# Reordering of the TensorE and VectorE work inside the software-pipelined attention iteration

A Trainium2 kernel in raw Bass, reviewed for correctness before it was run.

## The reference

~~~python
import numpy as np
import jax
import jax.numpy as jnp
def _softmax(x, axis=-1):
    return jax.nn.softmax(x, axis=axis)
def _gelu(x):
    return jax.nn.gelu(x, approximate=True)
def _silu(x):
    return jax.nn.silu(x)
def _sigmoid(x):
    return jax.nn.sigmoid(x)
def _layernorm(x, axis=-1, eps=1e-05):
    m = jnp.mean(x, axis=axis, keepdims=True)
    v = jnp.var(x, axis=axis, keepdims=True)
    return (x - m) / jnp.sqrt(v + eps)
def _scatter_add(tgt, idx, src, axis=0):
    return tgt.at[idx].add(src)
def _segment_sum(src, seg, n):
    return jax.ops.segment_sum(src, seg, n)
kernel_name = 'mk_adaln_attn_ffn_d1_seqx_r4_bd2cd5'
def setup_inputs(seed: int=0):
    np.random.seed(seed)
    _w = jnp.asarray
    def _rec_inputs():
        import jax
        import jax.numpy as jnp
        _rk = jax.random.key(seed)
        x = -7.109e-05 + 0.9999 * jax.random.normal(jax.random.fold_in(_rk, 1), (16, 256, 256), jnp.float32)
        _lenS = 256 - jax.random.randint(jax.random.fold_in(_rk, 7), (16,), 0, max(1, 256 // 4) + 1, jnp.int32)
        _lenS2 = 256 - jax.random.randint(jax.random.fold_in(_rk, 8), (16,), 0, max(1, 256 // 4) + 1, jnp.int32)
        itok_B_0_8 = jax.random.randint(jax.random.fold_in(_rk, 11), (16,), 0, 9, jnp.int32)
        itok_B_0_15 = jax.random.randint(jax.random.fold_in(_rk, 12), (16,), 0, 16, jnp.int32)
        return (x, itok_B_0_8, itok_B_0_15)
    x, itok_B_0_8, itok_B_0_15 = _rec_inputs()
    def _L0_cond_setup():
        import jax, jax.numpy as jnp
        import numpy as np
        LN_EPS = 1e-05
        key = jax.random.key(seed)
        ks = jax.random.split(key, 8)
        B, S, H, A, L = (32, 512, 256, 64, 10)
        return {'hidden_states': jax.random.normal(ks[0], (B, S, H), dtype=jnp.float32), 'language_ids': jax.random.randint(ks[1], (B,), 0, L, dtype=jnp.int64), 'W1': jax.random.normal(ks[2], (L, H, A), dtype=jnp.float32) * (1.0 / np.sqrt(H)), 'b1': jnp.zeros((L, A), dtype=jnp.float32), 'W2': jax.random.normal(ks[3], (L, A, H), dtype=jnp.float32) * (1.0 / np.sqrt(A)), 'b2': jnp.zeros((L, H), dtype=jnp.float32), 'gamma': jnp.ones((L, H), dtype=jnp.float32), 'beta': jnp.zeros((L, H), dtype=jnp.float32)}
    _L0_cond_all = _L0_cond_setup()
    _L0_cond_in = {k: v for k, v in _L0_cond_all.items() if k in ('W1', 'b1', 'W2', 'b2', 'gamma', 'beta')}
    del _L0_cond_all
    def _L0_attn_setup():
        import jax, jax.numpy as jnp
        import numpy as np
        import math
        B, T, WIDTH, NUM_HEADS, WINDOW = (2, 512, 256, 16, 256)
        HEAD_DIM = WIDTH // NUM_HEADS
        _MIN_LOGITS_VALUE = -1e+30
        key = jax.random.key(seed)
        k1, k2, k3, k4, k5 = jax.random.split(key, 5)
        std = math.sqrt(1.0 / WIDTH)
        x = jax.random.normal(k1, (B, T, WIDTH), dtype=jnp.float32)
        segment_pos = jnp.tile(jnp.arange(T, dtype=jnp.int32)[None, :], (B, 1))
        Wq = jax.random.normal(k2, (WIDTH, WIDTH), dtype=jnp.float32) * std
        Wk = jax.random.normal(k3, (HEAD_DIM, WIDTH), dtype=jnp.float32) * std
        Wv = jax.random.normal(k4, (HEAD_DIM, WIDTH), dtype=jnp.float32) * std
        Wf = jax.random.normal(k5, (WIDTH, WIDTH), dtype=jnp.float32) * std
        bf = jnp.zeros((WIDTH,), dtype=jnp.float32)
        return {'x': x, 'segment_pos': segment_pos, 'Wq': Wq, 'Wk': Wk, 'Wv': Wv, 'Wf': Wf, 'bf': bf}
    _L0_attn_all = _L0_attn_setup()
    _L0_attn_in = {k: v for k, v in _L0_attn_all.items() if k in ('segment_pos', 'Wq', 'Wk', 'Wv', 'Wf', 'bf')}
    del _L0_attn_all
    def _L0_cond2_setup():
        import jax, jax.numpy as jnp
        import numpy as np
        B, N, DIM = (32, 256, 256)
        HID = 1024
        PART = 64
        OUT = 256
        SHARED = OUT - PART
        E = 16
        key = jax.random.key(seed)
        ks = jax.random.split(key, 8)
        s = 0.02
        return {'x': jax.random.normal(ks[0], (B, N, DIM), dtype=jnp.float32), 'indices': jax.random.randint(ks[1], (B,), 0, E, dtype=jnp.int64), 'fc1_w': jax.random.normal(ks[2], (HID, DIM), dtype=jnp.float32) * s, 'fc1_b': jnp.zeros((HID,), dtype=jnp.float32), 'fc2_w': jax.random.normal(ks[3], (SHARED, HID), dtype=jnp.float32) * s, 'fc2_b': jnp.zeros((SHARED,), dtype=jnp.float32), 'experts_w': jax.random.normal(ks[4], (E, PART, HID), dtype=jnp.float32) * s, 'experts_b': jnp.zeros((E, PART), dtype=jnp.float32)}
    _L0_cond2_all = _L0_cond2_setup()
    _L0_cond2_in = {k: v for k, v in _L0_cond2_all.items() if k in ('fc1_w', 'fc1_b', 'fc2_w', 'fc2_b', 'experts_w', 'experts_b')}
    del _L0_cond2_all
    def _L0_ffn_setup():
        import jax, jax.numpy as jnp
        import numpy as np
        D_IN, D_HID = (256, 1024)
        def _ternary(key, shape):
            return jax.random.randint(key, shape, -1, 2).astype(jnp.float32)
        def _tlin(x, w, s):
            return jnp.einsum('bsi,oi->bso', x, w) * s
        key = jax.random.key(seed)
        ks = jax.random.split(key, 12)
        inv = lambda fan: 1.0 / np.sqrt(fan).astype(np.float32)
        return {'x': jax.random.normal(ks[0], (4, 512, D_IN), dtype=jnp.float32), 'w1_w': _ternary(ks[1], (D_HID, D_IN)), 'w1_s': jax.random.uniform(ks[2], (D_HID,), dtype=jnp.float32) * inv(D_IN), 'w2_w': _ternary(ks[3], (D_HID, D_IN)), 'w2_s': jax.random.uniform(ks[4], (D_HID,), dtype=jnp.float32) * inv(D_IN), 'h1_w': _ternary(ks[5], (D_HID, D_HID)), 'h1_s': jax.random.uniform(ks[6], (D_HID,), dtype=jnp.float32) * inv(D_HID), 'h2_w': _ternary(ks[7], (D_HID, D_HID)), 'h2_s': jax.random.uniform(ks[8], (D_HID,), dtype=jnp.float32) * inv(D_HID), 'w3_w': _ternary(ks[9], (D_IN, D_HID)), 'w3_s': jax.random.uniform(ks[10], (D_IN,), dtype=jnp.float32) * inv(D_HID)}
    _L0_ffn_all = _L0_ffn_setup()
    _L0_ffn_in = {k: v for k, v in _L0_ffn_all.items() if k in ('w1_w', 'w1_s', 'w2_w', 'w2_s', 'h1_w', 'h1_s', 'h2_w', 'h2_s', 'w3_w', 'w3_s')}
    del _L0_ffn_all
    return {'x': x, 'itok_B_0_8': itok_B_0_8, 'itok_B_0_15': itok_B_0_15, 'L0_cond_W1': _L0_cond_in['W1'], 'L0_cond_b1': _L0_cond_in['b1'], 'L0_cond_W2': _L0_cond_in['W2'], 'L0_cond_b2': _L0_cond_in['b2'], 'L0_cond_gamma': _L0_cond_in['gamma'], 'L0_cond_beta': _L0_cond_in['beta'], 'L0_attn_segment_pos': _L0_attn_in['segment_pos'], 'L0_attn_Wq': _L0_attn_in['Wq'], 'L0_attn_Wk': _L0_attn_in['Wk'], 'L0_attn_Wv': _L0_attn_in['Wv'], 'L0_attn_Wf': _L0_attn_in['Wf'], 'L0_attn_bf': _L0_attn_in['bf'], 'L0_cond2_fc1_w': _L0_cond2_in['fc1_w'], 'L0_cond2_fc1_b': _L0_cond2_in['fc1_b'], 'L0_cond2_fc2_w': _L0_cond2_in['fc2_w'], 'L0_cond2_fc2_b': _L0_cond2_in['fc2_b'], 'L0_cond2_experts_w': _L0_cond2_in['experts_w'], 'L0_cond2_experts_b': _L0_cond2_in['experts_b'], 'L0_ffn_w1_w': _L0_ffn_in['w1_w'], 'L0_ffn_w1_s': _L0_ffn_in['w1_s'], 'L0_ffn_w2_w': _L0_ffn_in['w2_w'], 'L0_ffn_w2_s': _L0_ffn_in['w2_s'], 'L0_ffn_h1_w': _L0_ffn_in['h1_w'], 'L0_ffn_h1_s': _L0_ffn_in['h1_s'], 'L0_ffn_h2_w': _L0_ffn_in['h2_w'], 'L0_ffn_h2_s': _L0_ffn_in['h2_s'], 'L0_ffn_w3_w': _L0_ffn_in['w3_w'], 'L0_ffn_w3_s': _L0_ffn_in['w3_s']}
def reference(x, itok_B_0_8, itok_B_0_15, L0_cond_W1, L0_cond_b1, L0_cond_W2, L0_cond_b2, L0_cond_gamma, L0_cond_beta, L0_attn_segment_pos, L0_attn_Wq, L0_attn_Wk, L0_attn_Wv, L0_attn_Wf, L0_attn_bf, L0_cond2_fc1_w, L0_cond2_fc1_b, L0_cond2_fc2_w, L0_cond2_fc2_b, L0_cond2_experts_w, L0_cond2_experts_b, L0_ffn_w1_w, L0_ffn_w1_s, L0_ffn_w2_w, L0_ffn_w2_s, L0_ffn_h1_w, L0_ffn_h1_s, L0_ffn_h2_w, L0_ffn_h2_s, L0_ffn_w3_w, L0_ffn_w3_s):
    import jax
    import jax.numpy as jnp
    def _L0_cond_ref(hidden_states, language_ids, W1, b1, W2, b2, gamma, beta):
        import jax, jax.numpy as jnp
        import numpy as np
        LN_EPS = 1e-05
        w1 = W1[language_ids]
        w2 = W2[language_ids]
        h = jnp.einsum('bsh,bha->bsa', hidden_states, w1) + b1[language_ids][:, None, :]
        h = jax.nn.relu(h)
        adapted = jnp.einsum('bsa,bah->bsh', h, w2) + b2[language_ids][:, None, :]
        x = hidden_states + adapted
        mean = jnp.mean(x, axis=-1, keepdims=True)
        var = jnp.mean(jnp.square(x - mean), axis=-1, keepdims=True)
        normed = (x - mean) * jax.lax.rsqrt(var + LN_EPS)
        return normed * gamma[language_ids][:, None, :] + beta[language_ids][:, None, :]
    def _L0_attn_ref(x, segment_pos, Wq, Wk, Wv, Wf, bf):
        import jax, jax.numpy as jnp
        import numpy as np
        import math
        B, T, WIDTH, NUM_HEADS, WINDOW = (2, 512, 256, 16, 256)
        HEAD_DIM = WIDTH // NUM_HEADS
        _MIN_LOGITS_VALUE = -1e+30
        b, t, _ = x.shape
        q = (x @ Wq.T).reshape(b, t, NUM_HEADS, HEAD_DIM)
        k = x @ Wk.T
        v = x @ Wv.T
        scale = 1.0 / math.sqrt(HEAD_DIM)
        logits = jnp.einsum('btnh,bsh->bnts', q, k) * scale
        pos = jnp.arange(t)
        q_pos = pos[:, None]
        k_pos = pos[None, :]
        mask = (q_pos >= k_pos) & (q_pos <= k_pos + WINDOW)
        masked = jnp.where(mask[None, None, :, :], logits, _MIN_LOGITS_VALUE)
        probs = jax.nn.softmax(masked.astype(jnp.float32), axis=-1).astype(logits.dtype)
        out = jnp.einsum('bnts,bsh->btnh', probs, v).reshape(b, t, WIDTH)
        return out @ Wf.T + bf
    def _L0_cond2_ref(x, indices, fc1_w, fc1_b, fc2_w, fc2_b, experts_w, experts_b):
        import jax, jax.numpy as jnp
        import numpy as np
        B, N, DIM = (32, 256, 256)
        HID = 1024
        PART = 64
        OUT = 256
        SHARED = OUT - PART
        E = 16
        h = jax.nn.gelu(jnp.einsum('bnd,hd->bnh', x, fc1_w) + fc1_b, approximate=False)
        shared = jnp.einsum('bnh,sh->bns', h, fc2_w) + fc2_b
        We = experts_w[indices]
        be = experts_b[indices]
        expert_x = jnp.einsum('bnh,bph->bnp', h, We) + be[:, None, :]
        return jnp.concatenate([shared, expert_x], axis=-1)
    def _L0_ffn_ref(x, w1_w, w1_s, w2_w, w2_s, h1_w, h1_s, h2_w, h2_s, w3_w, w3_s):
        import jax, jax.numpy as jnp
        import numpy as np
        D_IN, D_HID = (256, 1024)
        def _ternary(key, shape):
            return jax.random.randint(key, shape, -1, 2).astype(jnp.float32)
        def _tlin(x, w, s):
            return jnp.einsum('bsi,oi->bso', x, w) * s
        h = jax.nn.silu(_tlin(x, w1_w, w1_s)) * _tlin(x, w2_w, w2_s)
        h = jax.nn.gelu(_tlin(h, h1_w, h1_s), approximate=False)
        h = jax.nn.gelu(_tlin(h, h2_w, h2_s), approximate=False)
        return _tlin(h, w3_w, w3_s)
    x = x + _L0_attn_ref(_L0_cond_ref(x, itok_B_0_8, L0_cond_W1, L0_cond_b1, L0_cond_W2, L0_cond_b2, L0_cond_gamma, L0_cond_beta), L0_attn_segment_pos, L0_attn_Wq, L0_attn_Wk, L0_attn_Wv, L0_attn_Wf, L0_attn_bf)
    x = x + _L0_ffn_ref(_L0_cond2_ref(x, itok_B_0_15, L0_cond2_fc1_w, L0_cond2_fc1_b, L0_cond2_fc2_w, L0_cond2_fc2_b, L0_cond2_experts_w, L0_cond2_experts_b), L0_ffn_w1_w, L0_ffn_w1_s, L0_ffn_w2_w, L0_ffn_w2_s, L0_ffn_h1_w, L0_ffn_h1_s, L0_ffn_h2_w, L0_ffn_h2_s, L0_ffn_w3_w, L0_ffn_w3_s)
    return x
_drawn_inputs = setup_inputs
def setup_inputs(seed=0):
    import zlib
    import numpy as np
    out = dict(_drawn_inputs(seed))
    spreads = {'L0_cond_b1': (0.0, 0.1),
     'L0_cond_b2': (0.0, 0.1),
     'L0_cond_gamma': (1.0, 0.2),
     'L0_cond_beta': (0.0, 0.1),
     'L0_attn_bf': (0.0, 0.1),
     'L0_cond2_fc1_b': (0.0, 0.1),
     'L0_cond2_fc2_b': (0.0, 0.1),
     'L0_cond2_experts_b': (0.0, 0.1)}
    factors = {}
    for name, (base, spread) in spreads.items():
        noise = np.random.default_rng([zlib.crc32(name.encode()), seed]).standard_normal(out[name].shape)
        drawn = base * np.exp(spread * noise) if base else spread * noise
        out[name] = jnp.asarray(drawn.astype(out[name].dtype))
    for name, factor in factors.items():
        out[name] = (out[name] * factor).astype(out[name].dtype)
    return out
~~~

## The kernel before

This version passed the check below.

Parts that the change does not touch are left out, as marked.

~~~python
from contextlib import ExitStack
import numpy as np
import concourse.bass as bass
from concourse import mybir
F32 = mybir.dt.float32
F32R = mybir.dt.float32r
BF16 = mybir.dt.bfloat16
I32 = mybir.dt.int32
U32 = mybir.dt.uint32
ALU = mybir.AluOpType
ACT = mybir.ActivationFunctionType
AX = mybir.AxisListType
P = 128
B, T, D = 16, 256, 256
KD = D // P
NT = T // P
TOK = B * T
L, A = 10, 64
NH, HD = 16, 16
NP = NH // 2
SLOT = 64
MAX_ROW = 3 * HD
HID = 1024
KH = HID // P
E, PART = 16, 64
SHARED = D - PART
EPS = 1e-5
QSCALE = HD ** -0.5
HEAD = 1
HEAD_STARTED = "xa_split expert_split y_ready yc_split out_ready unit_mm prod_ready act_ready y_stored x1_stored x1_out c_act out_stored".split()
TW = 512
TILES = TOK // TW
BT = TW // T
# ... lines 34 to 38 left out
FFN_COLS = W3_AT + KH * D
LATE = (2, 5)
C_UNITS = 4 * KH + KD
FILLS = 6
UNITS = 2 * FILLS
SHARE = FFN_COLS // B
CHECK = FFN_COLS // TILES
def max_fill(f):
    return (0, 4 * f, 4) if f < 2 else (1, 2 * (f - 2), 2)
def score_fill(f):
    if f in LATE:
        return 4 * LATE.index(f), 4, P, P
    return 2 * [0, 1, None, 2, 3][f], 2, 0, 0
def build(nc, x_t, x_tok, lang, expert, cond_w1, cond_w2, cond_vec, w_qv, w_k, w_f, b_f, ident_d, mask_d, key_row_d,
          fc1_w, fc1_b, fc2_w, fc2_b, exp_w, exp_b, ffn_d, ffn_s, out_t):
    ctx = ExitStack()
    with ctx:
        def sb(name, shape, dt=F32, where=ctx):
            return where.enter_context(nc.sbuf_tensor(name, shape, dt))
        def sem(name):
            return ctx.enter_context(nc.semaphore(name))
        banks = [ctx.enter_context(nc.psum_tensor(f"bank{i}", [P, 512], F32)) for i in range(8)]
        ring, side, max_bank, score_bank = banks[0:2], banks[2:4], banks[4:6], banks[6:8]
        ffn_scratch = nc.dram_tensor("ffn_scratch", (P, FFN_COLS), F32).ap()
        x1_scratch = nc.dram_tensor("x1_scratch", (P, KD, TOK), F32).ap()
        y_scratch = nc.dram_tensor("y_scratch", (P, KD, TOK), F32).ap()
# ... lines 65 to 175 left out
        def _(sp):
            def load_front(n):
                l = sp.value_load(lang[0:1, bass.ds(n, 1)], min_val=0, max_val=L - 1)
                if not is_first(n):
                    sp.wait_ge(s["adapted_mm"], n)
                sp.dma_start(xt[:, :, :], x_t[:, :, bass.ds(n * T, T)]).then_inc(s["front_loaded"], 16)
                sp.dma_start(w1c[:, :, :], cond_w1[bass.ds(l, 1)].rearrange("a p k h -> p (a k) h")).then_inc(s["front_loaded"], 16)
                sp.dma_start(w2c[:, :], cond_w2[bass.ds(l, 1)].rearrange("a p h -> p (a h)")).then_inc(s["front_loaded"], 16)
                if not is_first(n):
                    sp.wait_ge(s["u_out"], n)
                    sp.wait_ge(s["norm_t_out"], n)
# ... lines 187 to 189 left out
            def load_resid(b):
                if not is_first(b):
                    sp.wait_ge(s["x1_out"], HEAD + KD * b)
                sp.dma_start(resid[:, :, :], x_t[:, :, bass.ds(b * T, T)]).then_inc(s["resid_loaded"], 16)
# ... lines 194 to 269 left out
            def cond2_tile(t, more):
                if not is_first(t):
                    sp.wait_ge(s["expert_split"], HEAD + BT * t)
                    sp.wait_ge(s["y_ready"], HEAD + (1 + BT) * t)
                    settle(sp, "sp_settled")
                load_expert(t)
                if more:
                    load_x(t + 1)
                else:
                    sp.wait_ge(s["xa_split"], HEAD + TILES)
                    sp.wait_ge(s["y_stored"], HEAD + 16)
# ... lines 281 to 291 left out
            def ffn_tile(t, more):
                if not is_first(t):
                    sp.wait_ge(s["out_ready"], HEAD + KD * t)
                sp.dma_start(resid2[:, :, :], x1_scratch[:, :, bass.ds(t * TW, TW)]).then_inc(s["resid2_loaded"], 16)
# ... lines 296 to 304 left out
        def _(pool):
# ... lines 306 to 337 left out
            def causal(b, f):
                pool.wait_ge(s["exp_done"], UNITS * b + 2 * f + 2)
                settle(pool, "pool_settled")
                first = score_fill(f)[0]
                v = p1[:, first // 4] if f in LATE else p0[:, first // 2]
                v = v.rearrange("p a c t -> p (a c) t")[:, :, 0:P]
                nc.gpsimd.affine_select(out=v, in_=v, compare_op=ALU.is_ge, fill=0.0, base=0,
                                        pattern=[[0, v.shape[1]], [1, P]], channel_multiplier=-1).then_inc(s["masked"], 1)
            def iteration(b, odd, front, maxima, softmax, tail):
                if maxima:
                    move_values(b + 1, 1 - odd, tail)
                if softmax:
                    causal(b, 0)
                if front:
                    rstd_of(b + 2)
                if softmax:
                    for f in range(1, 4):
                        causal(b, f)
                if front:
                    high_again(b + 2, 0)
                if softmax:
                    causal(b, 4)
                if front:
                    move_keys(b + 2, odd, softmax)
                if softmax:
                    causal(b, 5)
                if front:
                    high_again(b + 2, 1)
            rstd_of(0)
# ... lines 367 to 387 left out
        def _(act):
# ... lines 389 to 401 left out
            def exponential(b, u):
                act.wait_ge(s["score_mm"], UNITS * b + u + 1)
                f, par = u // 2, u % 2
                first = score_fill(f)[0]
                dst = p1[:, first // 4, par] if f in LATE else p0[:, first // 2, par]
                nc.scalar.activation(dst.rearrange("p c t -> p (c t)"), score_bank[par][:, :], ACT.Exp).then_inc(s["exp_done"], 1)
            def products_out(b, late):
                act.wait_ge(s["late_mm" if late else "early_mm"], b + 1)
                g = 2 if late else 0
                nc.scalar.activation(pv[:, g:g + 2, :], ring[0 if late else 1][:, :].rearrange("p (g t) -> p g t", g=2),
                                     ACT.Copy).then_inc(s["late_out" if late else "early_out"], 1)
            def attention_out(b):
                act.wait_ge(s["att_t_mm"], b + 1)
                nc.scalar.activation(att_t[:, :, :], side[1][:, :].rearrange("p (k t) -> p k t", k=KD), ACT.Copy).then_inc(s["att_t_out"], 1)
            def maxima_out(n):
                act.wait_ge(s["max_t_mm"], n + 1)
                if not is_first(n):
                    act.wait_ge(s["maxima_moved"], 64 * n)
                nc.scalar.activation(m_t[:, :], max_bank[1][0:4 * NP, 0:T], ACT.Copy).then_inc(s["max_t_out"], 1)
            def iteration(b, odd, front, maxima, softmax, tail):
                if maxima:
                    queries_out(b + 1, 1 - odd, 0, 0)
                    queries_out(b + 1, 1 - odd, 0, 1)
                if front:
                    hidden(b + 2)
                if tail:
# ... lines 428 to 434 left out
                if softmax:
                    for u in range(3, 8):
                        exponential(b, u)
                    products_out(b, False)
                if front:
                    affine(b + 2)
                if tail:
# ... lines 442 to 456 left out
            with act.Fori(0, TILES) as t:
                for m in range(KH):
                    act.wait_ge(s["unit_mm"], HEAD + (KH + KD) * t + m + 1)
                    if m >= 2:
                        act.wait_ge(s["act_ready"], HEAD + KH * t + m - 1)
                    else:
                        act.wait_ge(s["act_ready"], HEAD + KH * t)
                    nc.scalar.activation(g_raw[:, m % 2, :], banks[m % 6][:, :], ACT.Gelu, bias=fc1_bias[:, m:m + 1]).then_inc(s["raw_ready"], 1)
# ... lines 465 to 467 left out
            with act.Fori(0, TILES) as t:
                for m in range(KH):
                    act.wait_ge(s["c_mm"], C_UNITS * t + 2 * m + 1)
                    if m >= 2:
                        act.wait_ge(s["prod_ready"], HEAD + KH * t + m - 1)
                    else:
                        act.wait_ge(s["prod_ready"], HEAD + KH * t)
                    nc.scalar.activation(sil[:, m % 2, :], banks[(2 * m) % 8][:, :], ACT.Silu, scale=SC_W1[:, m:m + 1]).then_inc(s["sil_ready"], 1)
                for layer in range(2):
                    for m in range(KH):
                        g = 2 * KH + layer * KH + m
                        act.wait_ge(s["c_mm"], C_UNITS * t + g + 1)
                        act.wait_ge(s["c_ready"], 3 * KH * t + (1 + layer) * KH + m - 1)
                        sc = (SC_H1, SC_H2)[layer]
                        nc.scalar.activation(h_raw[:, m % 2, :], banks[g % 8][:, :], ACT.Gelu, scale=sc[:, m:m + 1]).then_inc(s["c_act"], 1)
        @block.vector
        def _(dve):
            def add_adapted(n):
                dve.wait_ge(s["adapted_mm"], n + 1)
                nc.vector.tensor_tensor(u[:, :, :], side[1][:, :].rearrange("p (t d) -> p t d", t=NT), xtok[:, :, :], ALU.add).then_inc(s["u_out"], 1)
                dve.wait_ge(s["u_out"], n + 1)
                for t in range(NT):
                    nc.vector.bn_stats(stats[:, t, :], u[:, t, :]).then_inc(s["stats_ready"], 1)
                dve.wait_ge(s["stats_ready"], NT * (n + 1))
                settle(dve, "dve_settled")
                for t in range(NT):
                    nc.vector.bn_aggr(moments[:, t, :], stats[:, t, :]).then_inc(s["moments_ready"], 1)
                dve.wait_ge(s["moments_ready"], NT * (n + 1))
                nc.vector.tensor_scalar(veps[:, :], moments[:, :, 1], EPS, None, ALU.add).then_inc(s["veps_ready"], 1)
            def normalise(n):
                dve.wait_ge(s["rstd_ready"], n + 1)
                for t in range(NT):
                    nc.vector.tensor_scalar(norm[:, t, :], u[:, t, :], moments[:, t, 0:1], rstd[:, t:t + 1],
                                            ALU.subtract, ALU.mult).then_inc(s["norm_ready"], 1)
            def keys_of(n):
                dve.wait_ge(s["keys_mm"], n + 1)
                if not is_first(n):
                    dve.wait_ge(s["keys_moved"], n)
                src = side[0]
                nc.vector.tensor_scalar(keys_new[:, :], src[:, 0:T], key_row[:, :], None, ALU.add).then_inc(s["keys_hi"], 1)
                dve.wait_ge(s["keys_hi"], n + 1)
                nc.vector.tensor_tensor(keys_new[32:64, :], src[32:64, 0:T], keys_new[32:64, :].bitcast(F32), ALU.subtract).then_inc(s["keys_low"], 1)
                nc.vector.tensor_tensor(keys_new[96:128, :], src[96:128, 0:T], keys_new[96:128, :].bitcast(F32), ALU.subtract).then_inc(s["keys_out"], 1)
            def queries_of(n, t):
                dve.wait_ge(s["qv_mm"], NT * n + t + 1)
                if not is_first(n):
                    dve.wait_ge(s["values_moved"], n)
                src = max_bank[0] if t else side[1]
                q = src[:, 0:D].rearrange("p (h c) -> p h c", h=NH)
                nc.vector.tensor_scalar(q_parts[:, t, :, 0:HD].bitcast(F32R), q, QSCALE, None, ALU.mult).then_inc(s["q_hi"], 1)
                dve.wait_ge(s["q_hi"], NT * n + t + 1)
                nc.vector.scalar_tensor_tensor(out=q_parts[:, t, :, HD:2 * HD].bitcast(F32R), in0=q, scalar=QSCALE, in1=q_parts[:, t, :, 0:HD],
                                               op0=ALU.mult, op1=ALU.subtract).then_inc(s["q_low"], 1)
                nc.vector.tensor_copy(values_new[:, t, 0:HD], src[:, D:D + HD]).then_inc(s["qv_out"], 1)
            def maximum(n, u):
                dve.wait_ge(s["max_mm"], UNITS * n + u + 1)
                t, first, pairs = max_fill(u // 2)
                nc.vector.tensor_reduce(neg_max[:, t, first:first + pairs, u % 2],
                                        max_bank[u % 2][:, :].rearrange("p (c k) -> p c k", c=pairs),
                                        AX.X, ALU.max, negate=True).then_inc(s["max_out"], 1)
            def split_fc1(k):
                dve.wait_ge(s["raw_loaded"], 48 + 16 * k)
                nc.vector.tensor_copy(fc1_hi[:, k, :], fc1_raw[:, :]).then_inc(s["fc1_hi_made"], 1)
                dve.wait_ge(s["fc1_hi_made"], k + 1)
                nc.vector.tensor_tensor(fc1_lo[:, k, :], fc1_raw[:, :], fc1_hi[:, k, :].bitcast(F32), ALU.subtract).then_inc(s["fc1_split"], 1)
            def split_maxima(b):
                dve.wait_ge(s["max_out"], UNITS * (b + 1))
                nm = neg_max[:, :, :, :].rearrange("p t c a -> p t a c")
                nc.vector.tensor_copy(m2[:, :, :, 0, :].bitcast(F32R), nm).then_inc(s["m2_hi"], 1)
                dve.wait_ge(s["m2_hi"], b + 1)
                nc.vector.tensor_tensor(m2[:, :, :, 1, :].bitcast(F32R), nm, m2[:, :, :, 0, :], ALU.subtract).then_inc(s["m2_ready"], 1)
            def attention(b, t):
                dve.wait_ge(s["pv_t_mm"], NT * b + t + 1)
                o = side[t][:, :].rearrange("p (h c) -> p h c", h=NH)
                nc.vector.reciprocal(recip[:, t, :], o[:, :, HD]).then_inc(s["recip_done"], 1)
                dve.wait_ge(s["recip_done"], NT * b + t + 1)
                nc.vector.tensor_tensor(att[:, t, :].rearrange("p (h c) -> p h c", h=NH), o[:, :, 0:HD],
                                        recip[:, t, :].rearrange("p (h c) -> p h c", c=1).broadcast_to([P, NH, HD]), ALU.mult).then_inc(s["att_out"], 1)
            def add_residual(b):
                dve.wait_ge(s["resid_loaded"], 16 * (b + 1))
                dve.wait_ge(s["x1_stored"], HEAD + 16 * b)
                dve.wait_ge(s["proj_mm"], b + 1)
                for m in range(KD):
                    nc.vector.scalar_tensor_tensor(out=x1[:, m, :], in0=side[0][:, m * T:(m + 1) * T], scalar=bf[:, m:m + 1], in1=resid[:, m, :],
                                                   op0=ALU.add, op1=ALU.add).then_inc(s["x1_out"], 1)
            def iteration(b, odd, front, maxima, softmax, tail):
                if maxima:
                    maximum(b + 1, 0)
                    maximum(b + 1, 1)
                else:
                    split_fc1(0)
                if front:
                    add_adapted(b + 2)
                if maxima:
                    maximum(b + 1, 2)
                    maximum(b + 1, 3)
                if tail:
                    attention(b - 1, 0)
                if maxima:
                    maximum(b + 1, 4)
                if tail:
                    attention(b - 1, 1)
                if maxima:
                    maximum(b + 1, 5)
                    maximum(b + 1, 6)
                if front:
                    normalise(b + 2)
                if maxima:
                    for u in range(7, 10):
                        maximum(b + 1, u)
                if front:
                    keys_of(b + 2)
                if maxima:
                    maximum(b + 1, 10)
                    maximum(b + 1, 11)
                    split_maxima(b + 1)
                if front:
                    queries_of(b + 2, 0)
                if tail:
                    add_residual(b - 1)
                if front:
                    queries_of(b + 2, 1)
            def split_x(t):
                dve.wait_ge(s["xa_loaded"], 16 * (t + 1))
                if not is_first(t):
                    dve.wait_ge(s["unit_mm"], HEAD + (KH + KD) * (t - 1) + KH)
                nc.vector.tensor_copy(xa_hi[:, :, :], xa[:, :, :]).then_inc(s["xa_hi"], 1)
                dve.wait_ge(s["xa_hi"], t + 1)
                nc.vector.tensor_tensor(xa_lo[:, :, :], xa[:, :, :], xa_hi[:, :, :].bitcast(F32), ALU.subtract).then_inc(s["xa_split"], 1)
            nc.vector.memset(h_t[A:A + 1, :], 1.0).then_inc(s["row_made"], 1)
            dve.wait_ge(s["front_loaded"], 80)
            add_adapted(0)
            normalise(0)
            dve.wait_ge(s["const_made"], 5)
            dve.wait_ge(s["const_loaded"], 112)
            keys_of(0)
            queries_of(0, 0)
            queries_of(0, 1)
            all_iterations(dve, iteration)
            split_fc1(1)
            split_x(0)
            attention(B - 1, 0)
            attention(B - 1, 1)
            add_residual(B - 1)
            dve.wait_ge(s["x1_out"], HEAD + KD * B)
            dve.wait_ge(s["fc1_split"], KD)
            dve.sem_inc(s["phase1_over"], 1)
            dve.wait_ge(s["phase1_over"], 4)
            dve.wait_ge(s["ffn_loaded"], 16 * B)
            def split_y(t):
                dve.wait_ge(s["yc_loaded"], 16 * (t + 1))
                if is_first(t):
                    dve.wait_ge(s["unit_mm"], HEAD + (KH + KD) * (TILES - 1) + KH)
                else:
                    dve.wait_ge(s["c_mm"], C_UNITS * (t - 1) + 2 * KH)
                nc.vector.tensor_copy(yc_hi[:, :, :], yc[:, :, :]).then_inc(s["yc_hi"], 1)
                dve.wait_ge(s["yc_hi"], t + 1)
                nc.vector.tensor_tensor(yc_lo[:, :, :], yc[:, :, :], yc_hi[:, :, :].bitcast(F32), ALU.subtract).then_inc(s["yc_split"], 1)
            def or_bits(t):
                dve.wait_ge(s["bits_step"], t + 1)
                nc.vector.tensor_tensor(bits[:, :], bits[:, :], ffn_w[:, bass.ds(t * CHECK, CHECK)].bitcast(U32), ALU.bitwise_or).then_inc(s["bits_step"], 1)
            def split_fc2b():
                for j in range(BT):
                    nc.vector.tensor_copy(fc2b_hi[:, :, j, 0:SHARED - P], fc2_raw[:, :, P:SHARED]).then_inc(s["fc2_hi_made"], 1)
                dve.wait_ge(s["fc2_hi_made"], 1 + BT)
                for j in range(BT):
                    nc.vector.tensor_tensor(fc2b_lo[:, :, j, 0:SHARED - P], fc2_raw[:, :, P:SHARED], fc2b_hi[:, :, j, 0:SHARED - P].bitcast(F32),
                                            ALU.subtract).then_inc(s["fc2_split"], 1)
            def cond2_tile(t, more):
                if not more:
                    or_bits(t)
                for m in range(KH):
                    dve.wait_ge(s["raw_ready"], KH * t + m + 1)
                    nc.vector.tensor_copy(g_hi[:, m, :], g_raw[:, m % 2, :]).then_inc(s["hi_ready"], 1)
                    dve.wait_ge(s["hi_ready"], KH * t + m + 1)
                    nc.vector.tensor_tensor(g_lo[:, m, :], g_raw[:, m % 2, :], g_hi[:, m, :].bitcast(F32), ALU.subtract).then_inc(s["act_ready"], 1)
                if more:
                    if is_first(t):
                        split_fc2b()
                    split_x(t + 1)
                    or_bits(t)
                else:
                    split_y(0)
                    dve.wait_ge(s["bits_step"], TILES + 1)
                    nc.vector.tensor_scalar(bits[:, :], bits[:, :], 0xFFF, None, ALU.bitwise_and).then_inc(s["bits_step"], 1)
                    dve.wait_ge(s["bits_step"], TILES + 2)
                    nc.vector.tensor_reduce(bits_top[:, :], bits[:, :], AX.X, ALU.max).then_inc(s["bits_step"], 1)
                    dve.wait_ge(s["bits_step"], TILES + 3)
                    nc.vector.tensor_copy(low_bits[:, :], bits_top[:, :]).then_inc(s["bits_max"], 1)
                dve.wait_ge(s["bias_loaded"], 16 * (1 + BT) + 16 * BT * (t + 1))
                if not is_first(t):
                    dve.wait_ge(s["y_stored"], HEAD + 16 * t)
                dve.wait_ge(s["unit_mm"], HEAD + (KH + KD) * t + KH + 1)
# ... lines 661 to 684 left out
            def ffn_tile(t, more):
                for m in range(KH):
                    dve.wait_ge(s["sil_ready"], KH * t + m + 1)
                    dve.wait_ge(s["c_mm"], C_UNITS * t + 2 * m + 2)
                    if m < 2 and not is_first(t):
                        dve.wait_ge(s["c_ready"], 3 * KH * t)
                    nc.vector.scalar_tensor_tensor(out=h_raw[:, m % 2, :], in0=banks[(2 * m + 1) % 8][:, :], scalar=SC_W2[:, m:m + 1],
# ... lines 692 to 700 left out
                dve.wait_ge(s["resid2_loaded"], 16 * (t + 1))
                if not is_first(t):
                    dve.wait_ge(s["out_stored"], HEAD + 16 * t)
                for m in range(KD):
# ... lines 705 to 711 left out
        def _(pe):
# ... lines 713 to 715 left out
            def adapter_in(n, tail):
                pe.wait_ge(s["front_loaded"], 80 * (n + 1))
                if not is_first(n):
                    pe.wait_ge(s["keys_out"], n)
                    if tail:
# ... lines 721 to 724 left out
            def adapter_out(n):
                pe.wait_ge(s["hidden_out"], n + 1)
                if not is_first(n):
                    pe.wait_ge(s["qv_out"], NT * (n - 1) + 1)
                for t in range(NT):
# ... lines 730 to 744 left out
            def project_queries(n, t, tail):
                if t == 0:
                    if tail:
                        pe.wait_ge(s["att_t_out"], n - 2)
                elif not is_first(n):
                    pe.wait_ge(s["max_out"], UNITS * n)
                dst = max_bank[0] if t else side[1]
                for k in range(KD):
                    last = mm(dst[:, 0:D + HD], norm_t[:, k, t * P:(t + 1) * P], wqv[:, k, :], start=k == 0, stop=k == KD - 1)
# ... lines 754 to 768 left out
            def max_scores(n, odd, u):
# ... lines 770 to 773 left out
                if u == 0:
                    pe.wait_ge(s["keys_moved"], n + 1)
                    pe.wait_ge(s["qv_out"], NT * (n + 1))
                elif u == 1 and not is_first(n):
                    pe.wait_ge(s["max_t_out"], n)
                elif u >= 2:
# ... lines 780 to 792 left out
            def scores(b, odd, u):
                if u == 0:
                    pe.wait_ge(s["maxima_moved"], 64 * (b + 1))
                if u >= 2 or not is_first(b):
                    pe.wait_ge(s["exp_done"], UNITS * b + u - 1)
                first, pairs, k0, q0 = score_fill(u // 2)
# ... lines 799 to 802 left out
            def products(b, odd, late, maxima):
                pe.wait_ge(s["masked"], FILLS * b + (6 if late else 3))
                if late and maxima:
                    pe.wait_ge(s["q_t_out"], 4 * (b + 2) + 1)
                elif late:
                    pe.wait_ge(s["late_out"], b)
                elif maxima:
                    pe.wait_ge(s["q_t_out"], 4 * (b + 2))
                else:
                    pe.wait_ge(s["early_out"], b)
                if not late:
                    pe.wait_ge(s["values_moved"], b + 1)
                dst = ring[0 if late else 1]
                for g in (2, 3) if late else (0, 1):
                    at = (g % 2) * T
                    for key_tile in range(NT):
                        for j in range(4):
                            c, par = j // 2, j % 2
                            rows = slice(32 * j, 32 * (j + 1))
                            if key_tile == 0:
                                last = mm(dst[rows, at:at + T], values[odd][:, 0, :], p0[:, g, par, c, :], start=True, stop=False)
                            else:
                                last = mm(dst[rows, at + P:at + T], values[odd][:, 1, :], p1[:, g // 2, par, 2 * (g % 2) + c, :],
                                          start=False, stop=True)
                last.then_inc(s["late_mm" if late else "early_mm"], 1)
            def products_transposed(b, t, front):
                if t == 0:
                    pe.wait_ge(s["early_out"], b + 1)
                    pe.wait_ge(s["late_out"], b + 1)
                    if front:
                        pe.wait_ge(s["hidden_out"], b + 4)
                    else:
                        pe.wait_ge(s["x1_out"], HEAD + KD * b)
                elif front:
                    pe.wait_ge(s["u_out"], b + 4)
                else:
                    pe.wait_ge(s["qv_out"], NT * (B - 1) + 1)
                    pe.wait_ge(s["att_t_out"], b)
                for g in range(4):
                    last = nc.tensor.transpose(side[t][:, g * P:(g + 1) * P], pv[:, g, t * P:(t + 1) * P], ident[:, :])
                last.then_inc(s["pv_t_mm"], 1)
            def attention_transposed(b):
                pe.wait_ge(s["att_out"], NT * (b + 1))
                for k in range(KD):
                    for t in range(NT):
                        last = nc.tensor.transpose(side[1][:, k * T + t * P:k * T + (t + 1) * P], att[:, t, k * P:(k + 1) * P], ident[:, :])
                last.then_inc(s["att_t_mm"], 1)
            def project_out(b, front):
                pe.wait_ge(s["att_t_out"], b + 1)
                if front:
                    pe.wait_ge(s["keys_out"], b + 4)
                for m in range(KD):
                    for k in range(KD):
                        last = mm(side[0][:, m * T:(m + 1) * T], wf[:, k, m * P:(m + 1) * P], att_t[:, k, :], start=k == 0, stop=k == KD - 1)
                last.then_inc(s["proj_mm"], 1)
            def iteration(b, odd, front, maxima, softmax, tail):
                other = 1 - odd
                if maxima:
                    queries_transposed(b + 1, 0, 0, tail)
                    queries_transposed(b + 1, 0, 1, tail)
                if front:
                    adapter_in(b + 2, tail)
                if maxima:
                    max_scores(b + 1, other, 0)
                    max_scores(b + 1, other, 1)
                if front:
                    adapter_out(b + 2)
                if tail:
                    products(b - 1, other, True, maxima)
                if maxima:
                    max_scores(b + 1, other, 2)
                if softmax:
                    scores(b, odd, 0)
                    scores(b, odd, 1)
                if maxima:
                    max_scores(b + 1, other, 3)
                if softmax:
                    scores(b, odd, 2)
                if maxima:
                    queries_transposed(b + 1, 1, 0, tail)
                    queries_transposed(b + 1, 1, 1, tail)
                if softmax:
                    scores(b, odd, 3)
                if tail:
                    products_transposed(b - 1, 0, front)
                if softmax:
                    scores(b, odd, 4)
                if maxima:
                    max_scores(b + 1, other, 4)
                if tail:
                    products_transposed(b - 1, 1, front)
                if maxima:
                    max_scores(b + 1, other, 5)
                if softmax:
                    scores(b, odd, 5)
                if maxima:
                    max_scores(b + 1, other, 6)
                if softmax:
                    scores(b, odd, 6)
                if maxima:
                    max_scores(b + 1, other, 7)
                if softmax:
                    scores(b, odd, 7)
                    products(b, odd, False, maxima)
                if front:
                    norm_transposed(b + 2, tail)
                if tail:
                    attention_transposed(b - 1)
                if maxima:
                    max_scores(b + 1, other, 8)
                if softmax:
                    scores(b, odd, 8)
                if maxima:
                    max_scores(b + 1, other, 9)
                if front:
                    project_keys(b + 2)
                if softmax:
                    scores(b, odd, 9)
                if maxima:
                    max_scores(b + 1, other, 10)
                    max_scores(b + 1, other, 11)
                if front:
                    project_queries(b + 2, 0, tail)
                if tail:
                    project_out(b - 1, front)
                if softmax:
                    scores(b, odd, 10)
                    scores(b, odd, 11)
                if maxima:
                    maxima_transposed(b + 1)
                if front:
                    project_queries(b + 2, 1, tail)
            pe.wait_ge(s["row_made"], 1)
            adapter_in(0, False)
            adapter_out(0)
            pe.wait_ge(s["const_loaded"], 112)
            pe.wait_ge(s["const_made"], 5)
            pe.wait_ge(s["ident_made"], 1)
            norm_transposed(0, False)
            project_keys(0)
            project_queries(0, 0, False)
            project_queries(0, 1, False)
            all_iterations(pe, iteration)
            products(B - 1, 1, True, False)
            products_transposed(B - 1, 0, False)
            products_transposed(B - 1, 1, False)
            attention_transposed(B - 1)
            project_out(B - 1, False)
            pe.wait_ge(s["late_mm"], B)
            pe.wait_ge(s["proj_mm"], B)
            pe.sem_inc(s["phase1_over"], 1)
            with pe.Fori(0, TILES) as t:
                pe.wait_ge(s["xa_split"], HEAD + t + 1)
                for m in range(KH):
                    if m == 2:
                        pe.wait_ge(s["x1_out"], HEAD + KD * B)
                    elif m >= 6:
                        pe.wait_ge(s["raw_ready"], KH * t + m - 5)
                    cols = slice(m * P, (m + 1) * P)
                    passes = [(w, v, k) for w, v in ((fc1_hi, xa_hi), (fc1_hi, xa_lo), (fc1_lo, xa_hi)) for k in range(KD)]
                    for i, (w, v, k) in enumerate(passes):
                        last = mm(banks[m % 6][:, :], w[:, k, cols], v[:, k, :], start=i == 0, stop=i == len(passes) - 1)
                    last.then_inc(s["unit_mm"], 1)
                pe.wait_ge(s["y_ready"], HEAD + (1 + BT) * t)
                pe.wait_ge(s["fc2_split"], 1)
                for k in range(KH):
                    pe.wait_ge(s["act_ready"], HEAD + KH * t + k + 1)
                    for i, (w, v) in enumerate(((fc2a_hi, g_hi), (fc2a_hi, g_lo), (fc2a_lo, g_hi))):
                        last = mm(banks[6][:, :], w[:, k, :], v[:, k, :], start=k == 0 and i == 0, stop=k == KH - 1 and i == 2)
                last.then_inc(s["unit_mm"], 1)
                pe.wait_ge(s["expert_split"], HEAD + BT * (t + 1))
                pe.wait_ge(s["fc2_split"], 1 + BT)
                for j in range(BT):
                    for k in range(KH):
                        for i, (w, v) in enumerate(((fc2b_hi, g_hi), (fc2b_hi, g_lo), (fc2b_lo, g_hi))):
                            last = mm(banks[7][:, j * T:(j + 1) * T], w[:, k, j, :], v[:, k, j * T:(j + 1) * T],
                                      start=k == 0 and i == 0, stop=k == KH - 1 and i == 2)
                last.then_inc(s["unit_mm"], 1)
            pe.wait_ge(s["bits_max"], 1)
            mm(banks[2][0:1, 0:1], low_bits[:, :], ones[:, :], start=True, stop=True).then_inc(s["bits_summed"], 1)
            pe.wait_ge(s["flag_ready"], 1)
            pe.sem_inc(s["phase2_over"], 1)
            def ffn(dt):
                def w_at(at, k, width, m):
                    w = ffn_w[:, at + k * width + m * P:at + k * width + (m + 1) * P]
                    return w if dt is F32R else w.bitcast(dt)
                def v_at(v, k):
                    return v[:, k, :] if dt is F32R else v[:, k, :].bitcast(dt)
                def part(bank, at, width, m, hi, lo, tiles, k, ready):
                    if ready is not None and m == 0:
                        pe.wait_ge(s["c_ready"], ready + k + 1)
                    for i, v in enumerate((hi, lo)):
                        last = mm(bank, w_at(at, k, width, m), v_at(v, k), start=k == 0 and i == 0, stop=k == tiles - 1 and i == 1)
# ... lines 996 to 1000 left out
                with pe.Fori(0, TILES) as t:
# ... lines 1002 to 1017 left out
                    for layer, at in enumerate((H1_AT, H2_AT)):
                        for m in range(0 if layer else 2, KH):
                            if layer == 0:
                                pe.wait_ge(s["prod_ready"], HEAD + KH * t + 5 + m // 2)
                            else:
                                pe.wait_ge(s["c_act"], HEAD + 2 * KH * t + m + 1)
                            unit(banks[m][:, :], at, HID, m, h_hi[layer], h_lo[layer], KH, 3 * KH * t + layer * KH)
# ... lines 1025 to 1036 left out
def kernel(**inputs):
# ... lines 1038 to 1081 left out
    for name, v in a.items():
        v = np.ascontiguousarray(v)
        arrays[f"in_{name}"] = v
        args[name] = nc.dram_tensor(f"in_{name}", v.shape, mybir.dt.from_np(v.dtype), kind="ExternalInput").ap()
    out_t = nc.dram_tensor("out_t", (P, KD, TOK), F32, kind="ExternalOutput").ap()
# ... lines 1087 to 1091 left out
~~~

## The change

The change reschedules one iteration of the attention pipeline. On TensorE the second half of the transposed products and the transposed attention of batch b-1 move later, so that score and maximum units of the current batches run in between and the array does not stall on VectorE or ScalarE. On VectorE the second `attention` call moves behind maxima 5 to 7 and `normalise(b + 2)` to match the new TensorE order. No arithmetic, buffer or semaphore count is meant to change.

~~~diff
--- before.py
+++ after.py
@@ -550,32 +550,32 @@
                 for m in range(KD):
                     nc.vector.scalar_tensor_tensor(out=x1[:, m, :], in0=side[0][:, m * T:(m + 1) * T], scalar=bf[:, m:m + 1], in1=resid[:, m, :],
                                                    op0=ALU.add, op1=ALU.add).then_inc(s["x1_out"], 1)
             def iteration(b, odd, front, maxima, softmax, tail):
+                if not maxima:
+                    split_fc1(0)
                 if maxima:
                     maximum(b + 1, 0)
                     maximum(b + 1, 1)
-                else:
-                    split_fc1(0)
                 if front:
                     add_adapted(b + 2)
                 if maxima:
                     maximum(b + 1, 2)
                     maximum(b + 1, 3)
                 if tail:
                     attention(b - 1, 0)
                 if maxima:
-                    maximum(b + 1, 4)
+                    for u in range(4, 7):
+                        maximum(b + 1, u)
+                if front:
+                    normalise(b + 2)
+                if maxima:
+                    maximum(b + 1, 7)
                 if tail:
                     attention(b - 1, 1)
                 if maxima:
-                    maximum(b + 1, 5)
-                    maximum(b + 1, 6)
-                if front:
-                    normalise(b + 2)
-                if maxima:
-                    for u in range(7, 10):
-                        maximum(b + 1, u)
+                    maximum(b + 1, 8)
+                    maximum(b + 1, 9)
                 if front:
                     keys_of(b + 2)
                 if maxima:
                     maximum(b + 1, 10)
@@ -888,31 +888,30 @@
                 if softmax:
                     scores(b, odd, 4)
                 if maxima:
                     max_scores(b + 1, other, 4)
+                    max_scores(b + 1, other, 5)
+                if softmax:
+                    scores(b, odd, 5)
+                if maxima:
+                    max_scores(b + 1, other, 6)
+                if softmax:
+                    scores(b, odd, 6)
+                if maxima:
+                    max_scores(b + 1, other, 7)
+                if softmax:
+                    scores(b, odd, 7)
+                    products(b, odd, False, maxima)
                 if tail:
                     products_transposed(b - 1, 1, front)
-                if maxima:
-                    max_scores(b + 1, other, 5)
-                if softmax:
-                    scores(b, odd, 5)
-                if maxima:
-                    max_scores(b + 1, other, 6)
-                if softmax:
-                    scores(b, odd, 6)
-                if maxima:
-                    max_scores(b + 1, other, 7)
-                if softmax:
-                    scores(b, odd, 7)
-                    products(b, odd, False, maxima)
                 if front:
                     norm_transposed(b + 2, tail)
+                if maxima:
+                    max_scores(b + 1, other, 8)
+                if softmax:
+                    scores(b, odd, 8)
                 if tail:
                     attention_transposed(b - 1)
-                if maxima:
-                    max_scores(b + 1, other, 8)
-                if softmax:
-                    scores(b, odd, 8)
                 if maxima:
                     max_scores(b + 1, other, 9)
                 if front:
                     project_keys(b + 2)
~~~

## The check

The check is the build for the chip, then a run in the instruction-level simulator with its race detector on. The run must end, and the outputs must be finite and agree with the reference within bounds. The ways it can end:

A. it passes
B. a data race: two accesses to the same memory (SBUF, PSUM or DRAM) that nothing orders, a PSUM bank conflict among them
C. a semaphore race: a wait that different increments can meet, or an increment or clear that is not ordered with a wait and can change what the wait sees
D. deadlock or hang: instructions wait on each other for ever, whether the build finds the cycle, the simulator stops, or the run times out
E. NaN or inf turns up in an output or on the way
F. wrong values: finite, but they differ from the reference by more than the check allows
G. a read of memory that was never written or still holds another tile's data, or an access out of bounds
H. the build refuses the kernel: no space, an operand or instruction that the hardware rules do not allow, or a check of the builder such as low-precision accumulation
I. the chip stops the program with an error

## The review, before the run

The change edits no wait and no increment, only program order. What can break is any ordering that was implied by program order on one engine and is now reversed.

**pv (SBUF), least trusted.** `pv` has one copy: `products_out` writes `pv[:, g:g + 2, :]` with no parity index.
- Writer: ScalarE `products_out(b, False)` fills groups 0 and 1. Its only wait is `act.wait_ge(s["late_mm" if late else "early_mm"], b + 1)`.
- Reader: TensorE `products_transposed(b - 1, 1, front)` reads `pv[:, g, t * P:(t + 1) * P]` for g = 0..3, that is columns 128..255 of all four groups of batch b-1.

In the old order, `products_transposed(b - 1, 1)` came before `products(b, odd, False, maxima)` on TensorE. By the Trainium skill's TensorE page, matmuls complete in program order. So `early_mm >= b + 1` also meant that the transposes of batch b-1 were finished, and that protected `pv`.

In the new order, `products(b, odd, False, maxima)` comes first and raises `early_mm` to b+1. The transposes follow it.

With b = 1, `early_mm` reaches 2 and ScalarE may overwrite `pv[:, 0:2, :]` with batch 1. TensorE is meanwhile about to transpose batch 0 from `pv[:, 0:2, 128:256]`.

Other orderings that might close it:
- ScalarE, earlier in the iteration: exponentials 3..7 wait for `score_mm` up to 12b+8, which `scores(b, odd, 7)` provides before the products. This says nothing about the transposes.
- TensorE at t == 1: the waits are `u_out >= b + 3` with front, or `qv_out` and `att_t_out` without it. None concerns ScalarE's early copy of batch b.
- The `early_out` and `late_out` waits are only at t == 0, for batch b-1.
- `pv_t_mm` is waited on by VectorE's `attention`; `products_out` does not wait on it.

Read and write are therefore unordered in every trip with both tail and softmax. If the write wins, heads of groups 0 and 1 for the second token tile take batch b's products, which are finite wrong values. The race detector should report it first.

The late half is safe. `products_out(b, True)` waits for `late_mm`, which is raised in the next iteration, after these transposes.

**side[1].** `adapted` is read by `add_adapted(b + 2)` before the transposes, through `u_out >= b + 3`. `attention_transposed` waits for `att_out >= NT * b`, so both reads of the side banks are done. `project_queries(b + 2, 0)` waits for `att_t_out`. Safe.

**side[0].** Its products transposes and `attention(b - 1, 0)` keep their places. Nothing in the visible code gets weaker.

**Deadlock.** VectorE now runs maxima 4, 5, 6, `normalise`, maximum 7, then `attention(b - 1, 1)`. TensorE issues max units 4..7 before `products_transposed(b - 1, 1)`, and that before `norm_transposed`.
- `normalise` needs `rstd_of(b + 2)`, which in GpSimd order needs only `causal(b, 0)`, so exponentials 0 and 1.
- `products(b, False)` needs `masked` at 6b+3, `q_t_out` and `values_moved`; none needs the moved transposes.
- `attention_transposed` needs attention 1, which needs maximum 7, already issued by TensorE.
- `scores(b, odd, 8)` needs exponentials through 6, which precede `attention_out`.

No cycle found.

**Counts.** Each call still runs once per iteration: 12 maxima, 2 attentions, and one each of `normalise` and `attention_transposed`. `max_out`, `att_out` and `pv_t_mm` keep their totals and their order within a batch. `split_fc1(0)` still runs exactly when `maxima` is false.

**att, recip, norm.** Each is read before its next writer. The next batch's `attention` waits for `pv_t_mm`, raised on TensorE after `attention_transposed` of the batch before.

**Shapes, dtypes, numerics, space.** No instruction or allocation changed, so a build refusal, NaN or out-of-bounds access has no new source.

Chances: A 5%, B 85%, C 2%, D 3%, E 0.5%, F 3%, G 0.5%, H 0.5%, I 0.5%.

Forecast: B

## The result

The version failed with a data race.

~~~text
RaceCondition: Single-core race (core 0)
WRITE(pv) without proper synchronization with prior op READ(pv) which is PE instruction #291, but this WRITE is only synchronized with PE instructions through #290.
Prior Instruction I-3239 :  PE Matmult wait:S[u_out]>=R[PE_tmp_3047] out=[dt.float32@bank3_set:[[512, 128], [1, 128]]] in=[dt.float32@ident_set:[[128, 128], [1, 128]], dt.float32@pv_set+128:[[1024, 128], [1, 128]]] start_tensor_calc=True stop_tensor_calc=True is_transpose=True tile_size=(128, 128) tile_position=(0, 0) 
Current Instruction I-1068 : ACT Activation wait:S[early_mm]>=R[Activation_tmp_1005] out=[dt.float32@pv_set:[[1024, 128], [1, 512]]] in=[dt.float32@bank1_set:[[512, 128], [1, 512]], 0, 1, 0] func=ActivationFunctionType.Copy  update:S[early_out]++1
~~~

## The repair

A later version passed the same check. Against the failing version:

~~~diff
--- before.py
+++ after.py
@@ -558,29 +558,27 @@
                     maximum(b + 1, 1)
                 if front:
                     add_adapted(b + 2)
                 if maxima:
                     maximum(b + 1, 2)
                     maximum(b + 1, 3)
                 if tail:
                     attention(b - 1, 0)
                 if maxima:
-                    for u in range(4, 7):
-                        maximum(b + 1, u)
-                if front:
-                    normalise(b + 2)
-                if maxima:
-                    maximum(b + 1, 7)
+                    maximum(b + 1, 4)
+                    maximum(b + 1, 5)
                 if tail:
                     attention(b - 1, 1)
-                if maxima:
-                    maximum(b + 1, 8)
-                    maximum(b + 1, 9)
+                if front:
+                    normalise(b + 2)
+                if maxima:
+                    for u in range(6, 10):
+                        maximum(b + 1, u)
                 if front:
                     keys_of(b + 2)
                 if maxima:
                     maximum(b + 1, 10)
                     maximum(b + 1, 11)
                     split_maxima(b + 1)
                 if front:
                     queries_of(b + 2, 0)
                 if tail:
@@ -884,39 +882,38 @@
                 if softmax:
                     scores(b, odd, 3)
                 if tail:
                     products_transposed(b - 1, 0, front)
                 if softmax:
                     scores(b, odd, 4)
                 if maxima:
                     max_scores(b + 1, other, 4)
                     max_scores(b + 1, other, 5)
+                if tail:
+                    products_transposed(b - 1, 1, front)
                 if softmax:
                     scores(b, odd, 5)
                 if maxima:
                     max_scores(b + 1, other, 6)
                 if softmax:
                     scores(b, odd, 6)
-                if maxima:
-                    max_scores(b + 1, other, 7)
-                if softmax:
                     scores(b, odd, 7)
                     products(b, odd, False, maxima)
-                if tail:
-                    products_transposed(b - 1, 1, front)
+                if maxima:
+                    max_scores(b + 1, other, 7)
                 if front:
                     norm_transposed(b + 2, tail)
-                if maxima:
-                    max_scores(b + 1, other, 8)
-                if softmax:
-                    scores(b, odd, 8)
                 if tail:
                     attention_transposed(b - 1)
+                if maxima:
+                    max_scores(b + 1, other, 8)
+                if softmax:
+                    scores(b, odd, 8)
                 if maxima:
                     max_scores(b + 1, other, 9)
                 if front:
                     project_keys(b + 2)
                 if softmax:
                     scores(b, odd, 9)
                 if maxima:
                     max_scores(b + 1, other, 10)
                     max_scores(b + 1, other, 11)
~~~

## Which parts matter

Each of these was run through the same check:

- only the part of the repair at lines 567 to 568 (from `for u in range(4, 7):`) of the failing version: deadlocked ("DeadlockException: Deadlock detected! / simulate(): machine quiescent with 31 timeline(s) still parked — deadlock: /   core 0 I-1634: parked on SemWait { wait: SyncWait { sync_type: semaphore, id: 136, ant_name: Some("max_out"), wait_mode: sem_ge_imm, wait_value: Some(12), wait_reg: None }, receive_overhead_ns: 7 }")
- only the part of the repair at lines 572 to 577 (from `maximum(b + 1, 7)`) of the failing version: failed with a data race ("RaceCondition: Single-core race (core 0) / WRITE(neg_max) without proper synchronization with prior op WRITE(neg_max) which is DVE instruction #31, but this WRITE is only synchronized with DVE instructions through #29. / Prior Instruction I-1615 : DVE TensorReduce wait:S[max_mm]>=7 out=[dt.float32@neg_max_set+20:[[32, 128], [2, 2]]] in=[dt.float32@bank4_set:[[512, 128], [256, 2], [1, 256]]] op=AluOpType.max axis=AxisListType.X negate=True  update:S[max_out]++1")
- only the part of the repair at lines 893 to 893 (from `if softmax:`) of the failing version: failed with a data race ("PsumBankConflict: PSUM bank conflict (core 0): PE WRITE(bank3) and the earlier DVE READ(bank3) both use PSUM bank 3, partitions 0-31, and nothing orders them: the earlier instruction is DVE instruction #100 and engine PE is only synchronized with DVE instructions through #94. Two engines may not access one 2048-byte PSUM bank within the same 32-partition quadrant at the same time, reads included and whether or not their bytes overlap (here partitions 0-127 on DVE and 0-127 on PE): the bank is one single-ported RAM per partition and the hardware does not ")
- only the part of the repair at lines 899 to 908 (from `if maxima:`) of the failing version: deadlocked ("DeadlockException: Deadlock detected! / simulate(): machine quiescent with 16 timeline(s) still parked — deadlock: /   core 0 I-1073: parked on SemWait { wait: SyncWait { sync_type: semaphore, id: 152, ant_name: Some("att_t_mm"), wait_mode: sem_ge_reg, wait_value: None, wait_reg: Some("Activation_tmp_1021") }, receive_overhead_ns: 8 }")
- the repair without its part at lines 567 to 568 (from `for u in range(4, 7):`) of the failing version: failed with a data race ("RaceCondition: Single-core race (core 0) / WRITE(neg_max) without proper synchronization with prior op WRITE(neg_max) which is DVE instruction #31, but this WRITE is only synchronized with DVE instructions through #29. / Prior Instruction I-1615 : DVE TensorReduce wait:S[max_mm]>=7 out=[dt.float32@neg_max_set+20:[[32, 128], [2, 2]]] in=[dt.float32@bank4_set:[[512, 128], [256, 2], [1, 256]]] op=AluOpType.max axis=AxisListType.X negate=True  update:S[max_out]++1")
- the repair without its part at lines 572 to 577 (from `maximum(b + 1, 7)`) of the failing version: deadlocked ("DeadlockException: Deadlock detected! / simulate(): machine quiescent with 31 timeline(s) still parked — deadlock: /   core 0 I-1634: parked on SemWait { wait: SyncWait { sync_type: semaphore, id: 136, ant_name: Some("max_out"), wait_mode: sem_ge_imm, wait_value: Some(12), wait_reg: None }, receive_overhead_ns: 7 }")

## Why

**The fault.** `pv` exists once: `products_out` writes `pv[:, g:g + 2, :]` with no parity index. On ScalarE, `products_out(b, False)` writes groups 0 and 1. Its only wait is `act.wait_ge(s["late_mm" if late else "early_mm"], b + 1)`, which `products(b, odd, False, maxima)` satisfies on TensorE.

Before the change, `products_transposed(b - 1, 1, front)` came before those products on TensorE. `early_mm` at b+1 therefore also meant that the transposes reading batch b-1 out of `pv` were finished. The change put the transposes behind the products, so `early_mm` rises before they are issued. No other wait on the ScalarE side covers them.

**The message.** Each operand matches this pair.
- The write covers `pv_set` from offset 0 for 512 elements, reads `bank1_set` (`ring[1]`) and updates `early_out`. That is `products_out(b, False)`.
- The prior read is a transpose from `pv_set+128` into `bank3_set` (`side[1]`) with a wait on `u_out`. That is group 0, t = 1, in an iteration with `front`.
- ScalarE is ordered through PE instruction #290 and the read is #291. This fits `early_mm` being raised on the last product and the first transpose following it.

**The repair.** Two changes on TensorE belong together. `products_transposed(b - 1, 1, front)` is inserted behind `max_scores(b + 1, other, 5)`, and the old call behind `products` is removed. The transposes again precede the increment of `early_mm`. This is a real ordering, not a silenced check.

Moving `max_scores` 7 and 8, `scores` 8 and `attention_transposed` has no bearing on `pv`. The VectorE lines touch neither `pv` nor `early_mm`.

**The runs of parts.** Most split a move in the middle and so test a different program.
- Line 893 alone appears to insert the call and keep the old one. The second set of transposes then writes `side[1]` while nothing makes it wait for VectorE's reads, which fits the bank 3 conflict.
- Lines 899 to 908 alone take the old call away without the new one. `pv_t_mm` then falls short, attention 1 never runs, and ScalarE parks on `att_t_mm`.
- Lines 567 to 568 alone appear to leave out `maximum(b + 1, 6)`. `max_out` stays at 11 against the wait for 12 in `split_maxima`.
- Lines 572 to 577 alone appear to run unit 6 twice. The message has `max_mm` >= 7 and `neg_max_set+20`, and unit 6 gives 16 + 4 = 20.
- The two runs that leave out one VectorE part give the same two failures. They show that these parts go together, not that the repair needs them.

**Not settled.** No run keeps the failing version's VectorE order with the TensorE order repaired. By reading, moving the one `products_transposed` call ahead of `products` should restore the order of this pair (not run). A wait for `pv_t_mm` >= NT * b in `products_out(b, False)` should also order the pair (not run). The trip of the reported pair is not counted out here.

## On a chip

Harm is possible: the Trainium skill's architecture page says that the engines run in parallel and synchronise only through semaphores, and no semaphore in the code orders this write after the read. If the ScalarE write landed first, the second token tile of batch b-1 would take batch b's products for groups 0 and 1, finite and without an error. How often the write would win is not shown.

## The review in hindsight

The review was right in letter, buffer and pair of instructions. The deciding step was to ask what protected `pv` before the change. It noted that `pv` has no parity index, and read the single wait in `products_out` together with the old TensorE order. From there it saw that `early_mm` no longer stood for finished transposes.

It then tried to close the gap with the other waits (`score_mm`, `u_out`, `pv_t_mm`) and found that none of them orders ScalarE's early copy after the moved transposes. It also separated the late half, which `late_mm` still covers in the next iteration. The tool's operands, `pv_set+128` as the read and 512 elements from `pv_set` as the write, are the ones it predicted. The evidence shows no flaw in its choice of `pv` or of this pair of instructions. One side remark is incomplete: `normalise` was said to need only `causal(b, 0)` in GpSimd order, but when `maxima` holds `move_values(b + 1, 1 - odd, tail)` also comes before `rstd_of(b + 2)`.

## What to carry to other kernels

When a call moves on one engine, list every semaphore raised by the work it moves past, and ask what each waiter took that semaphore to mean. A wait on an increment attached to a TensorE matmul also covers the matmuls and transposes issued before it, because these complete in program order; an increment on a sequencer-only instruction gives no such cover without a covering wait or an explicit drain. Moving a read behind the increment can therefore remove a buffer's only protection without editing a wait. Look first at buffers with a single copy that successive pipelined batches share. A partial revert that drops or doubles a call tests a different program, so check its call counts before drawing a conclusion from it.
